# A change to a kernel

A Trainium2 kernel in raw Bass. Each change is traced through the code before it is run; then its result is given, and at the end why.

## The inputs

The reference program's inputs, by name, type and shape:

~~~text
x: float32 [32, 128, 128]
ctx_768: float32 [32, 128, 96]
mask_BxS_bk0: bool [32, 128]
L0_xattn_Wq: float32 [128, 128]
L0_xattn_Wkv: float32 [256, 96]
L0_ffn_router_w: float32 [128, 8]
L0_ffn_router_b: float32 [8]
L0_ffn_w1: float32 [8, 128, 256]
L0_ffn_b1: float32 [8, 256]
L0_ffn_w2: float32 [8, 256, 128]
L0_ffn_b2: float32 [8, 128]
L1_xattn_w_q: float32 [128, 1024]
L1_xattn_w_k: float32 [96, 1024]
L1_xattn_w_v: float32 [96, 1024]
L1_xattn_w_out: float32 [1024, 128]
L1_xattn_b_out: float32 [128]
L1_ffn_w_router: float32 [16, 128]
L1_ffn_gate_up_proj: float32 [16, 128, 512]
L1_ffn_down_proj: float32 [16, 256, 128]
L1_ffn_w_gate: float32 [256, 128]
L1_ffn_w_up: float32 [256, 128]
L1_ffn_w_down: float32 [128, 256]
~~~

## The kernel

This version passes the check below. Parts that the changes do not touch are left out, as marked.

~~~python
import numpy as np
import concourse.bass as bass
from concourse import mybir
from contextlib import ExitStack
F32 = mybir.dt.float32
BF16 = mybir.dt.bfloat16
I32 = mybir.dt.int32
U8 = mybir.dt.uint8
ALU = mybir.AluOpType
ACT = mybir.ActivationFunctionType
AX = mybir.AxisListType
NB = 32
P = 128
# ... lines 14 to 20 left out
CB = DC // 32
UC = NH * D1 // QH
E0, F0, CAP = 8, 256, 1280
E1, F1 = 16, 256
EPS = 1e-5
LAST = NB - 1
NQD = NB // QH
STEPS = range(-QH - 1, NB)
ROUNDS = tuple((n,) for n in range(NQD))
NROUNDS = NQD
# ... lines 31 to 173 left out
NT1, TILES1 = NB + E1, NB + E1 - 1
# ... lines 175 to 178 left out
ZROW = E0 * CAPS
RING = 8
SENT = DM + 2
# ... lines 182 to 184 left out
ZROW1 = E1 * CAP1
SURPLUS = TILES1 - NB
XRING, YSEMS, XSEMS = NB, 8, 6
DEEP = 4
BEHIND = 3
FIRST_SHARED, BETWEEN = 16, 9
# ... lines 191 to 203 left out
PADS_READY, TILES_READY = NROUNDS + NQD + 1, NROUNDS + NQD + 2
# ... lines 205 to 211 left out
def unit_order():
    order, b = [("batch", n) for n in range(FIRST_SHARED)], FIRST_SHARED
    for t in range(TILES1):
        order.append(("tile", t))
        if t % BETWEEN == BETWEEN - 1 and t < TILES1 - BETWEEN:
            order.append(("batch", b))
            b += 1
    return order + [("batch", n) for n in range(b, NB)]
UNITS = unit_order()
NUNITS = len(UNITS)
# ... lines 222 to 227 stand in the diff
    if i < OWN_BANKS:
        return shared_before(i)
    return i - 4 if i < OWN_BANKS + 2 else i - 2
def within(t, n):
    return not isinstance(t, int) or 0 <= t < n
def build(nc, a, out):
    ctx = ExitStack()
    with ctx:
        def sb(name, shape, dt=F32):
            return ctx.enter_context(nc.sbuf_tensor(name, shape, dt))
        def sem(name):
            return ctx.enter_context(nc.semaphore(name))
        rows = sb("rows", [P, NB, W1])
        x = rows[:, :, SENT:W1]
        qpadf = rows[:, :, 0:DM].rearrange("p (u j) n -> p u j n", j=QH)
        ident = sb("ident", [P, P])
# ... lines 244 to 273 left out
        with ExitStack() as front_only:
            def fsb(name, shape, dt=F32):
                return front_only.enter_context(nc.sbuf_tensor(name, shape, dt))
# ... lines 277 to 293 left out
        pT = [sb(f"pT{h}", [P, 2, QH, P]) for h in range(2)]
# ... lines 295 to 307 left out
        ones = sb("ones", [P, P], BF16)
        rw = [sb("rw0", [DM, E0]), sb("rw1", [DM, E1])]
        rb0 = sb("rb0", [P, E0])
        rev = sb("rev", [P, E1])
# ... lines 312 to 320 stand in the diff
        lg, wk, oh1, oh2, rk = [sb(n, RT) for n in ("lg", "wk", "oh1", "oh2", "rk")]
        selq1, rkq1 = sb("selq1", [P, QH, E1], BF16), sb("rkq1", [P, QH, E1])
        sumq1, selsum1 = sb("sumq1", [P, E1], BF16), sb("selsum1", [P, E1], BF16)
        ids = sb("ids", [P, NB], I32)
# ... lines 325 to 328 left out
        slots0 = sb("slots0", [P, 2, NB], I32)
        tiles0 = sb("tiles0", [1, 3, TABLE0], I32)
        slot = [slots0[:, 0, :], slots0[:, 1, :], sb("slot2", [P, NB], I32)]
# ... lines 332 to 335 left out
        ohq = rkf[:, 320:448].rearrange("p (k b e) -> p k b e", k=2, e=E0)
        selq = sb("selq", RQ, BF16)
        bestq = sb("bestq", [P, 2 * QH])
        slotf = sb("slotf", [P, 2, 2 * QH])
# ... lines 340 to 348 stand in the diff
        past_buf = sb("past", [1, TABLE0 * NCK])
        left, upto, within_t = [lgf[:, n * NCELL:(n + 1) * NCELL] for n in range(3)]
        cell, cells_of = lgf[:, 3 * NCELL:3 * NCELL + 1], lgf[0:1, 4 * NCELL:4 * NCELL + TABLE0]
        chunk_of, tile_row = [oh1f[0:1, n * TABLE0:(n + 1) * TABLE0] for n in range(2)]
# ... lines 353 to 360 left out
        sgs = [t[:, :, :] for t in sg] + [pT[1][:, r, 0:2, :] for r in range(2)]
# ... lines 362 to 369 left out
        results = [gu[:, 2 * g:2 * g + 2, :].rearrange("p e f -> p (e f)").rearrange("p (b d) -> p b d", b=GROUP) for g in range(4)]
# ... lines 371 to 373 left out
        buf0 = nc.dram_tensor("buf0", (ZROW, DM), F32, kind="Internal").ap()
        eo0 = nc.dram_tensor("eo0", (ZROW + P + TABLE0 * P, DM), F32, kind="Internal").ap()
        buf1 = nc.dram_tensor("buf1", (ZROW1 + SURPLUS * P, SENT), F32, kind="Internal").ap()
        results1 = nc.dram_tensor("results1", (P * NB, DM), F32, kind="Internal").ap()
        kept = nc.dram_tensor("kept", (NSPILL, P, NCH * P), F32, kind="Internal").ap()
        keptv = nc.dram_tensor("keptv", (NSPILL, 2, P, NH * (D1 + 1)), BF16, kind="Internal").ap()
# ... lines 380 to 383 left out
        jf = ctx.enter_context(nc.psum_tensor("jf", [P, 512], F32))
# ... lines 385 to 412 left out
        zeroed = [sem(f"zeroed{n}") for n in range(2)]
# ... lines 414 to 416 left out
        sel_ready, rank_ready, out_stored = sem("sel_ready"), sem("rank_ready"), sem("out_stored")
        summed = [sem(f"summed_{n}") for n in ("pool", "dve")]
        slots_ready = sem("slots_ready")
# ... lines 420 to 422 left out
        class Moe:
            def __init__(self, n):
# ... lines 425 to 440 left out
                self.sy_full = sem("sy_full")
                self.sy_done = sem("sy_done")
        M0, M1 = Moe(0), Moe(1)
# ... lines 444 to 468 left out
        with nc.Block(no_gpsimd_drain=True) as block:
            NLATER, NEXPERTS, NWEIGHTS, NPADS = 16 * 12, 16 * EPARTS, 16 * 6, 16 * QH
            @block.sync
            def _(sp):
                def batches(bs, done):
                    sp.dma_start(x[:, bs, :], a["x"][:, bs, :]).then_inc(done, 16)
# ... lines 475 to 489 left out
                def load(pairs, done):
                    for dst, name in pairs:
                        sp.dma_start(dst[(slice(None),) * len(dst.shape)], a[name]).then_inc(done, 16)
# ... lines 493 to 501 left out
                def background(b):
# ... lines 503 to 507 left out
                    if b in at_batches:
                        for buf, r, m in zeros[1][at_batches.index(b)::len(at_batches)]:
                            sp.dma_start(buf[r:r + m * P, :].rearrange("(p m) d -> p m d", p=P), zero[:, 0:m, :])\
                                .then_inc(zeroed[1], 16)
# ... lines 512 to 517 left out
                def keep_values(i):
                    p, flat = i % 2, "p c n -> p (c n)"
                    sp.wait_ge(L1.v_free, 2 * i + 2)
                    for part in range(2):
                        sp.dma_start(keptv[i, part], va1[p][part][:, :, :].rearrange(flat)).then_inc(L1.v_io[p], 16)
# ... lines 523 to 539 left out
                def spread_quad(n):
# ... lines 541 to 547 left out
                    for to, src, done in ((qpadfb, qTqb, qpadfb_in), (qpadf, qTq, qpadf_in)):
                        for j in range(QH):
                            sp.dma_start(to[j::QH, us, j, :], src[p][j::QH, :].rearrange("p (u n) -> p u n", u=QH))\
                                .then_inc(done[p], 16)
                for n in range(1, NQD):
# ... lines 553 to 562 left out
                    if n <= NFILLS:
                        for buf, r, m in zeros[0][n - 1::NFILLS]:
                            sp.dma_start(buf[r:r + m * P, :].rearrange("(p m) d -> p m d", p=P), zero[:, 0:m, 0:DM])\
                                .then_inc(zeroed[0], 16)
# ... lines 567 to 586 left out
                def row_of(way, registers, t, limit):
                    if t % 4 == 0:
                        sp.load(registers[t // 4 % 2], tiles0[0:1, way, t:t + 4])
                    return sp.snap(registers[t // 4 % 2][t % 4], min_val=0, max_val=limit)
                def fetch_tile(t):
# ... lines 592 to 596 left out
                    row = row_of(1, row_in, t, ZROW - P)
                    sp.dma_start(xs[t % X0], buf0[bass.ds(row, P), :]).then_inc(M0.xs_in[t % X0], 16)
                def store_tile(n):
# ... lines 600 to 604 left out
                    row = row_of(2, row_out, n, ZROW + TABLE0 * P)
                    sp.dma_start(eo0[bass.ds(row, P), :], ysb[n % Y0]).then_inc(M0.y_out[n % Y0], 16)
# ... lines 607 to 614 left out
                for b in range(1, NB):
                    if 2 <= b + 1 < NKV:
                        reload_values(b + 1)
                    if 2 <= b + 2 < NKV:
                        reload_keys(b + 2)
                    if NKV + 2 <= b + 1 < NB:
                        sp.wait_ge(L1.v_full, b)
                        ctx_batch(b + 1)
# ... lines 623 to 629 stand in the diff
                        sp.dma_start(buf1[bass.ds(row, P), :], zero[:, 0, :]).then_inc(zeroed[1], 16)
                def experts_down(k):
                    es = slice(k * E1 // EPARTS, (k + 1) * E1 // EPARTS)
                    if k == 0:
                        sp.wait_ge(L1.v_full, NB)
# ... lines 635 to 638 left out
                def fetch_sorted(t):
                    if t == 0:
                        sp.wait_ge(slots_ready, TILES_READY)
                        sp.wait_ge(zeroed[1], 16 * (NZERO[1] + E1))
# ... lines 643 to 646 left out
                    if t % 4 == 0:
                        sp.load(row_in[t // 4 % 2], trow[0:1, t:t + 4])
                    row = sp.snap(row_in[t // 4 % 2][t % 4], min_val=0, max_val=ZROW1 + SURPLUS * P - P)
                    sp.dma_start(xs1[t % XRING], buf1[bass.ds(row, P), :]).then_inc(M1.xs_in[t % XSEMS], 16)
                def fetch_results(g):
                    sp.dma_start(results[g], result_rows[:, g * GROUP:(g + 1) * GROUP, :]).then_inc(M0.xs_in[g], 16)
                def store_results(first, end):
                    g = first // GROUP
                    sp.dma_start(out[:, first:end, :], results[g][:, first - g * GROUP:end - g * GROUP, :]).then_inc(out_stored, 16)
# ... lines 656 to 658 left out
                for t in range(TILES1):
                    fetch_sorted(t)
                sp.wait_ge(M1.staged, TILES1)
                for r in range(YSEMS):
                    sp.wait_ge(M1.y_out[r], 16 * len(range(r, TILES1, YSEMS)))
                for g in (0, 2, 1, 3):
                    fetch_results(g)
                for n in range(4):
# ... lines 667 to 678 stand in the diff
            def _(pool):
                nc.gpsimd.memset(ones[:, :], 1.0).then_inc(const_done, 1)
                nc.gpsimd.memset(unit[:, :], 1.0).then_inc(const_done, 1)
                nc.gpsimd.memset(selsum1[:, :], 0.0).then_inc(const_done, 1)
                nc.gpsimd.memset(mhalf[:, :], -0.5).then_inc(masked, 1)
# ... lines 684 to 694 left out
                nc.gpsimd.memset(einv[:, :], float(np.exp(-1.0))).then_inc(vq_clear, 1)
                pool.wait_ge(vq_clear, 1)
                nc.gpsimd.memset(vq[0][:, :, :, D0:D0 + 1], 1.0).then_inc(const_done, 1)
                for p in range(2):
                    for part in range(2):
                        nc.gpsimd.memset(va1[p][part][:, :, D1:D1 + 1], 1.0 - part).then_inc(const_done, 1)
                def rstd_first(n):
                    c, done = slice(n * QH, (n + 1) * QH), 2 + 5 * (n - 1)
                    pool.wait_ge(mv1_done, first_stats((n + 1) * QH - 1))
                    nc.gpsimd.tensor_scalar(ve1[:, c], mv1[:, c, 1], EPS, None, ALU.add).then_inc(root1, 1)
                    pool.wait_ge(root1, done + 1)
                    nc.gpsimd.tensor_tensor(rp1[:, c], ve1[:, c], mhalf[:, c], ALU.pow).then_inc(root1, 1)
                    pool.wait_ge(root1, done + 2)
                    nc.gpsimd.tensor_tensor(rs1[:, c], rp1[:, c], mask[:, c], ALU.mult).then_inc(root1, 1)
                    pool.wait_ge(root1, done + 3)
                    nc.gpsimd.tensor_tensor(nb1[:, c], mv1[:, c, 0], rs1[:, c], ALU.mult).then_inc(root1, 1)
                    pool.wait_ge(root1, done + 4)
                    nc.gpsimd.tensor_scalar(nb1[:, c], nb1[:, c], -1.0, None, ALU.mult).then_inc(root1, 1)
                def rstd_second(n):
                    c = slice(n * QH, (n + 1) * QH)
                    pool.wait_ge(mv2_done, (n + 1) * QH)
                    nc.gpsimd.tensor_scalar(ve2[:, c], mv2[:, c, 1], EPS, None, ALU.add).then_inc(root2, 1)
# ... lines 717 to 719 left out
                    nc.gpsimd.tensor_tensor(nb2[:, c], mv2[:, c, 0], rs2[:, c], ALU.mult).then_inc(root2, 1)
                    pool.wait_ge(root2, 4 * n + 3)
                    nc.gpsimd.tensor_scalar(nb2[:, c], nb2[:, c], -1.0, None, ALU.mult).then_inc(root2, 1)
                def spread(b):
                    pool.wait_ge(j_free, J_USE["q", 0] + 1)
                    nc.gpsimd.tensor_tensor(qpadf[:, b, :, :], qTq[0][:, b * P:(b + 1) * P].unsqueeze(1).broadcast_to([P, QH, P]),
                                            hm4[:, :].unsqueeze(2).broadcast_to([P, QH, P]),
                                            ALU.mult).then_inc(qpadf_done, 1)
# ... lines 728 to 732 left out
                def scatter_front(r, b, k):
                    if (b, k) == (0, 0):
                        pool.wait_ge(zeroed[0], 16 * NZERO[0])
                    pool.wait_ge(xn2_done, b + 1)
                    pool.wait_ge(slots_ready, r + 1)
# ... lines 738 to 741 left out
                def front():
                    plan = scatters()
                    pool.wait_ge(ident_loaded, 16)
                    nc.gpsimd.tensor_copy(identb[:, :], ident[:, :]).then_inc(const_done, 1)
# ... lines 746 to 784 left out
                def store_tiles(first, end):
                    for n in range(first, end):
# ... lines 787 to 791 left out
                        row = pool.snap(row_out[n % 4], min_val=0, max_val=ZROW + TABLE0 * P)
                        nc.gpsimd.dma_start(eo0[bass.ds(row, P), :], ysb[n % Y0]).then_inc(M0.y_out[n % Y0], 16)
                def fetch(t):
# ... lines 795 to 799 left out
                    for k in range(2):
                        nc.gpsimd.indirect_dma_start(
                            out=gb[t % 4 * 2 + k][:, :], out_offset=None, in_=eo0[0:ZROW + P, :],
                            in_offset=bass.IndirectOffsetOnAxis(ap=slots0[:, k, t:t + 1], axis=0)).then_inc(e_in[t % 4][k], 16)
# ... lines 804 to 811 left out
                def attention():
# ... lines 813 to 820 left out
                    def bias(t):
                        pool.wait_ge(L1.xn_ready, t + 1)
                        nc.gpsimd.tensor_tensor(x[:, t, :], x[:, t, :], bo1[:, :], ALU.add).then_inc(L1.biased, 1)
                    def score(q):
                        c = slice(QH * q, QH * q + QH)
                        pool.wait_ge(sel_ready, NROUNDS + q + 1)
# ... lines 827 to 855 left out
                    def send(n):
                        if n % QH == 0:
                            pool.wait_ge(slots_ready, NROUNDS + n // QH + 1)
# ... lines 859 to 890 left out
                for n in range(TILES1):
                    pool.wait_ge(M1.sy_done, PLACE["tile", n] + 1)
# ... lines 893 to 898 left out
                for r in range(YSEMS):
                    pool.wait_ge(M1.y_out[r], 16 * len(range(r, TILES1, YSEMS)))
                for n in range(4):
                    g, bs, c = n // 2, slice(n * QH, (n + 1) * QH), slice(n % 2 * QH, n % 2 * QH + QH)
                    pool.wait_ge(M0.xs_in[g], 16 * (len(range(g, NT0, X0)) + 1))
                    nc.gpsimd.tensor_tensor(results[g][:, c, :], results[g][:, c, :], x[:, bs, :], ALU.add).then_inc(summed[0], 1)
                nc.gpsimd.dma_reset()
            @block.tensor
            def _(pe):
# ... lines 908 to 1010 left out
                def rank_front(r):
                    nb = len(round_batches(r))
                    flat = selq[:, 0:nb, :].rearrange("p b e -> p (b e)")
                    pe.wait_ge(sel_ready, r + 1)
# ... lines 1015 to 1026 left out
                def cells_across():
                    pe.wait_ge(cells_ready, 1)
                    pe.wait_ge(o_free, O_USE["cells"])
                    nc.tensor.matmul(of[0:1, 0:P], cell, ident[:, :], start=True, stop=True).then_inc(o_full, 1)
# ... lines 1031 to 1253 left out
                def turn(b):
# ... lines 1255 to 1269 left out
                    if ranked_at(b) is not None:
                        pe.wait_ge(sel_ready, NROUNDS + ranked_at(b) + 1)
# ... lines 1272 to 1318 left out
                def shared_gate(b):
                    i = PLACE["batch", b]
# ... lines 1321 to 1327 left out
                                                start=True, stop=True)
                    last.then_inc(M1.g_full, 1)
                def shared_down(b):
                    i = PLACE["batch", b]
                    if b < 2:
# ... lines 1333 to 1338 stand in the diff
                expert = [[pe.alloc_register(f"expert{k}{u}") for u in range(4)] for k in range(2)]
                def tile_across(t):
                    pe.wait_ge(M1.scaled, t + 1)
                    if t < 2:
                        pe.wait_ge(M1.sy_done, OWN_BANKS - 2 + t + 1)
                    need(pe, M1.xt_evac, t - 1)
                    nc.tensor.transpose(turned_bank[t % 2][:, 0:P], xs1[t % XRING][:, 0:DM], ident[:, :]).then_inc(M1.xt_full, 1)
                def tile_gate(t):
                    i = PLACE["tile", t]
# ... lines 1348 to 1354 left out
                def tile_down(t):
                    i = PLACE["tile", t]
                    if t == 0:
                        pe.wait_ge(slots_ready, TILES_READY)
                        pe.wait_ge(weights_loaded, NWEIGHTS + 16 * EPARTS)
                    if t % 4 == 0:
                        pe.load(expert[t // 4 % 2], tei[0:1, t:t + 4])
                    e = pe.snap(expert[t // 4 % 2][t % 4], min_val=0, max_val=E1 - 1)
                    pe.wait_ge(M1.sh_done, i + 1)
                    need(pe, M1.sy_done, down_before(i) + 1)
                    for c in range(2):
                        last = nc.tensor.matmul(unit_bank(i), hT1[i % DEEP][:, c, :], down1[:, bass.ds(e, 1), c, :].squeeze(1),
# ... lines 1367 to 1373 left out
                def last_rows():
                    pe.wait_ge(L1.xnF_ready, NB)
                    nc.tensor.transpose(M1p[:, 1, P:2 * P], rows[:, LAST, 0:DM], ident[:, :]).then_inc(L1.moved_full, 1)
                def drain():
# ... lines 1378 to 1406 left out
                    for i in range(6, NUNITS + BEHIND):
                        kind, n = unit_at(i + 3)
                        if kind == "tile":
                            tile_across(n)
                        kind, n = unit_at(i)
                        if kind == "tile":
# ... lines 1413 to 1418 stand in the diff
                        else:
                            shared_down(n)
                def last_ranks():
                    pe.wait_ge(sel_ready, NROUNDS + NQD)
                    rank_rows(of[:, 0:QH * E1])
# ... lines 1424 to 1429 stand in the diff
                        if t == 0:
                            pe.wait_ge(tiles_ready, 1)
                        if t % 4 == 0:
                            pe.load(expert0[t // 4 % 3], tiles0[0:1, 0, t:t + 4])
                        pe.wait_ge(M0.xs_in[t % X0], 16 * (t // X0 + 1))
                        need(pe, M0.xt_evac, t - 1)
                        nc.tensor.transpose(xt_bank[t % 2][:, 0:P], xs[t % X0], ident[:, :]).then_inc(M0.xt_full, 1)
# ... lines 1437 to 1448 left out
                    if within(t - 4, NT0):
                        n = t - 4
                        e = pe.snap(expert0[n // 4 % 3][n % 4], min_val=0, max_val=E0 - 1)
# ... lines 1452 to 1456 left out
                        for f in range(2):
                            last = nc.tensor.matmul(st_bank[n % 2][:, 0:DM], hT1[n % DEEP][:, f, :],
                                                    w2r[:, bass.ds(e, 1), f, :].squeeze(1), start=(f == 0), stop=(f == 1))
# ... lines 1460 to 1502 left out
            def _(act):
                for dst, name, done in ((wk0, "wk0", k_loaded), (mask8, "mask", mask_loaded), (ident, "ident", ident_loaded),
                                        (wq0, "wq0", q_loaded), (hm4, "hm4", q_loaded), (wv0, "wv0", q_loaded)):
                    act.dma_start(dst[(slice(None),) * len(dst.shape)], a[name]).then_inc(done, 16)
                act.wait_ge(masked, 1)
                nc.scalar.activation(table[:, :], mhalf[:, 0:1], ACT.Exp)
                def norm_first(b):
# ... lines 1510 to 1513 left out
                    nc.scalar.activation(xq[n % 2][:, b % QH, :], x[:, b, :], ACT.Identity, bias=nb1[:, b:b + 1],
                                         scale=rs1[:, b:b + 1]).then_inc(xq_done, 1)
                def norm_second(t):
                    act.wait_ge(root2, 4 * (t // QH + 1))
                    nc.scalar.activation(xna0[:, t, :], x[:, t, :], ACT.Identity, bias=nb2[:, t:t + 1],
                                         scale=rs2[:, t:t + 1]).then_inc(xn2_done, 1)
# ... lines 1520 to 1546 left out
                def exponential_front(b, half):
                    act.wait_ge(sf_full, 4 * b + 2 * half + 2)
                    nc.scalar.activation(pTf[b % 2][:, 8 * half:8 * half + 8, :], sf[:, 2 * half:2 * half + 2, :],
                                         ACT.Exp, scale=D0 ** -0.5).then_inc(expf_done, 1)
# ... lines 1551 to 1559 left out
                def take_rows(n):
                    if rows_beside(n):
                        act.wait_ge(j_full, J_USE["rT", n] + 1)
                        nc.scalar.copy(xrTq[:, :], jf[:, :]).then_inc(j_free, 1)
# ... lines 1564 to 1700 left out
                def high_half(b, h):
                    act.wait_ge(L1.exp_done, 2 * b + h + 1)
                    act.wait_ge(L1.pv_full, 4 * (b - 1) + 2 * h + 2)
                    nc.scalar.copy(ph[h][:, :, :, :], pT[h][:, :, :, :]).then_inc(L1.ph_done[h], 1)
# ... lines 1705 to 1709 left out
                expert = [[act.alloc_register(f"staged{k}{u}") for u in range(4)] for k in range(2)]
                def stage_weights(t):
                    if t == 0:
                        act.wait_ge(slots_ready, TILES_READY)
                        act.wait_ge(experts_loaded, NEXPERTS)
                    if t % 4 == 0:
                        act.load(expert[t // 4 % 2], tei[0:1, t:t + 4])
                    e = act.snap(expert[t // 4 % 2][t % 4], min_val=0, max_val=E1 - 1)
# ... lines 1718 to 1723 stand in the diff
                        act.wait_ge(M1.g_full, PLACE["tile", t - DEEP] + 1)
                    nc.scalar.copy(xsT1[t % DEEP], turned_bank[t % 2][:, 0:P]).then_inc(M1.xt_evac, 1)
                def drain():
                    exponential(LAST, 0)
                    take("oT0", LAST - 1)
# ... lines 1729 to 1741 left out
                    nc.scalar.copy(xnFT[:, LAST, :], M1p[:, 1, P:2 * P]).then_inc(L1.moved_done, 1)
                    for i in range(3, NUNITS):
                        kind, n = unit_at(i + 3)
                        if kind == "tile":
                            take_turned(n)
# ... lines 1747 to 1752 stand in the diff
                        need(act, M0.h_full, t - DEEP + 1)
                        nc.scalar.copy(xsT0[t % DEEP], xt_bank[t % 2][:, 0:P]).then_inc(M0.xt_evac, 1)
                    if within(t - 2, NT0):
                        n = t - 2
                        act.wait_ge(M0.h_full, n + 1)
# ... lines 1758 to 1787 left out
            def _(dve):
# ... lines 1789 to 1811 left out
                def link(ins):
                    chain[0] += 1
                    ins.then_inc(rt, 1)
                    dve.wait_ge(rt, chain[0])
                def largest(src, best, nb):
                    tt = nc.vector.tensor_tensor
                    link(nc.vector.reduce_max(best, src, AX.X))
                    link(tt(wkq[:, 0:nb, :], src, best.unsqueeze(2).broadcast_to([P, nb, E0]), ALU.is_equal))
                def first_of(oh, nb):
                    tt, rv = nc.vector.tensor_tensor, rev[:, 0:E0].unsqueeze(1).broadcast_to([P, nb, E0])
# ... lines 1822 to 1842 left out
                def end_second(r):
                    nb = len(round_batches(r))
                    first_of(ohq[:, 1, 0:nb, :], nb)
                    nc.vector.tensor_tensor(selq[:, 0:nb, :], ohq[:, 0, 0:nb, :], ohq[:, 1, 0:nb, :], ALU.add)\
                        .then_inc(sel_ready, 1)
# ... lines 1848 to 1856 left out
                def take_ranks(r):
                    nb, tt = len(round_batches(r)), nc.vector.tensor_tensor
# ... lines 1859 to 1868 left out
                def make_slots(r):
                    bs = round_batches(r)
                    nb, c, tt = len(bs), slice(bs[0], bs[-1] + 1), nc.vector.tensor_tensor
# ... lines 1872 to 1875 left out
                    nc.vector.tensor_scalar(slots0[:, :, c], slotf[:, :, 0:nb], float(ZROW), None, ALU.add)\
                        .then_inc(slots_ready, 1)
                def number_cells():
# ... lines 1879 to 1881 left out
                    nc.vector.reduce_sum(cell, within_t, AX.X).then_inc(cells_ready, 1)
                def list_tiles():
                    ts, stt = nc.vector.tensor_scalar, nc.vector.scalar_tensor_tensor
# ... lines 1885 to 1891 left out
                    stt(tiles0[0:1, 0, :], chunk_of, -float(E0), cells_of, ALU.mult, ALU.add).then_inc(tiles_ready, 1)
                    link(ts(chunk_of, chunk_of, float(P - E0 * CAPS), None, ALU.mult))
                    link(stt(tile_row, cells_of, float(CAPS), chunk_of, ALU.mult, ALU.add))
                    ts(tiles0[0:1, 1, :], tile_row, 0.0, None, ALU.add).then_inc(tiles_ready, 1)
# ... lines 1896 to 1898 left out
                    ts(tiles0[0:1, 2, :], tile_row, 0.0, None, ALU.add).then_inc(tiles_ready, 1)
                def count_chosen(r):
                    nb, tt = len(round_batches(r)), nc.vector.tensor_tensor
# ... lines 1902 to 1914 left out
                def add_front(n):
                    dve.wait_ge(j_free, J_USE["oT", n] + 1)
                    nc.vector.tensor_tensor(x[:, n, :], x[:, n, :], o0[:, :], ALU.add).then_inc(xf_done, 1)
# ... lines 1918 to 1930 left out
                def normal_pair(t):
# ... lines 1932 to 1935 left out
                    for b in range(t, t + 2):
                        nc.vector.tensor_scalar(xq[0][:, b, :], x[:, b, :], mv1[:, b, 0:1], rs1[:, b:b + 1],
                                                ALU.subtract, ALU.mult).then_inc(xq_done, 1)
                def spread_coarse(b):
# ... lines 1940 to 1942 left out
                    nc.vector.tensor_tensor(qpadfb[:, b, :, :], jf[:, b * P:(b + 1) * P].unsqueeze(1).broadcast_to([P, QH, P]),
                                            hm4[:, :].unsqueeze(2).broadcast_to([P, QH, P]), ALU.mult).then_inc(qpadfb_done, 1)
                def front():
                    nc.vector.memset(qpadfb[:, QH:2 * QH, :, :], 0.0).then_inc(qpad_clear, 1)
                    nc.vector.memset(qpadf[:, QH:2 * QH, :, :], 0.0).then_inc(qpad_clear, 1)
                    for t in (0, 2):
                        stats_of(t, t + 2)
                        dve.wait_ge(mv1_done, first_stats(t + 1))
                        nc.vector.tensor_scalar(ve1[:, t:t + 2], mv1[:, t:t + 2, 1], EPS, None, ALU.add).then_inc(mv1_done, 1)
# ... lines 1952 to 2023 left out
                def high_half(b, h):
# ... lines 2025 to 2027 left out
                    nc.vector.tensor_copy(ph[h][:, :, :, :], pT[h][:, :, :, :]).then_inc(L1.ph_done[h], 1)
                def half_max(b, h):
                    dve.wait_ge(L1.m_full, 2 * b + h + 1)
                    need(dve, L1.c_full, b - 1)
                    nc.vector.reduce_max(cmx1[b % 2][:, :].rearrange("p (r k) -> p r k", r=2)[:, :, 4 * h:4 * h + 4],
                                         M1p[:, :, :].rearrange("p r (c k) -> p r c k", c=4), AX.X).then_inc(L1.max_done, 1)
# ... lines 2034 to 2049 left out
                def combine_with(t, k):
                    dve.wait_ge(e_in[t % 4][k], 16 * (t // 4 + 1))
                    need(dve, e_used, 2 * t + k)
                    nc.vector.scalar_tensor_tensor(x[:, t, :], gb[t % 4 * 2 + k][:, :], wt[k][:, t:t + 1],
                                                   x[:, t, :], ALU.mult, ALU.add).then_inc(e_used, 1)
# ... lines 2055 to 2060 left out
                def aggregate_before(t):
                    link(nc.vector.bn_aggr(mvA[:, t, :], stA[t % 2][:, :]))
                    nc.vector.tensor_scalar(veA[:, t:t + 1], mvA[:, t, 1:2], EPS, None, ALU.add).then_inc(L1.veA_done, 1)
                def normal_before(t):
# ... lines 2065 to 2067 left out
                    nc.vector.tensor_scalar(xn[t % 2][:, :], x[:, t, :], mvA[:, t, 0:1], rsA[:, t:t + 1],
                                            ALU.subtract, ALU.mult).then_inc(L1.xn_ready, 1)
# ... lines 2070 to 2072 left out
                def aggregate_after(n):
                    link(nc.vector.bn_aggr(mvF[:, n, :], stF[n % 2][:, :]))
                    nc.vector.tensor_scalar(veF[:, n:n + 1], mvF[:, n, 1:2], EPS, None, ALU.add).then_inc(L1.veF_done, 1)
                def normal_after(n):
                    dve.wait_ge(L1.rsF_done, n + 1)
                    nc.vector.tensor_scalar(rows[:, n, 0:DM], x[:, n, :], mvF[:, n, 0:1], rstd[:, n:n + 1],
                                            ALU.subtract, ALU.mult).then_inc(L1.xnF_ready, 1)
                def choose_expert(q):
                    tt, c, w = nc.vector.tensor_tensor, slice(QH * q, QH * q + QH), wk[:, 0:QH, :]
# ... lines 2082 to 2088 left out
                    nc.vector.tensor_scalar(selq1[:, :, :], oh1[:, c, :], 1.0, None, ALU.mult).then_inc(sel_ready, 1)
                def make_slots1(q, ranks):
                    tt, c, w = nc.vector.tensor_tensor, slice(QH * q, QH * q + QH), wk[:, 0:QH, :]
# ... lines 2092 to 2097 left out
                    nc.vector.tensor_scalar(slot[2][:, c], v3[:, c], 0.0, None, ALU.add).then_inc(slots_ready, 1)
                def keep_ranks(q):
                    tt, c = nc.vector.tensor_tensor, slice(QH * q, QH * q + QH)
# ... lines 2101 to 2172 left out
                def product(i):
                    dve.wait_ge(M1.sg_done, i + 1)
                    need(dve, M1.sy_full, i - DEEP + 1)
                    nc.vector.tensor_tensor(hT1[i % DEEP], sgs[i % DEEP],
                                            gs_bank[shared_slot(i)][:, 2 * P:4 * P].rearrange("p (c n) -> p c n", c=2),
                                            ALU.mult).then_inc(M1.sh_done, 1)
                def scale(t):
                    dve.wait_ge(M1.xs_in[t % XSEMS], 16 * (t // XSEMS + 1))
                    nc.vector.tensor_scalar(xs1[t % XRING][:, 0:DM], xs1[t % XRING][:, 0:DM],
                                            xs1[t % XRING][:, SCORE:SCORE + 1], None, ALU.mult).then_inc(M1.scaled, 1)
                def add_shared(b):
                    i = PLACE["batch", b]
                    dve.wait_ge(M1.sy_full, i + 1)
                    nc.vector.tensor_tensor(x[:, b, :], x[:, b, :], unit_bank(i), ALU.add).then_inc(M1.sy_done, 1)
                def keep_output(t):
                    i = PLACE["tile", t]
                    dve.wait_ge(M1.sy_full, i + 1)
                    nc.vector.tensor_copy(xs1[t % XRING][:, 0:DM], unit_bank(i)).then_inc(M1.sy_done, 1)
                def last_sum(b):
# ... lines 2192 to 2206 stand in the diff
                    if part == 0:
                        dve.wait_ge(L1.lg_done, LAST)
                        link(nc.vector.reduce_max(v1[:, c], lg[:, c, :], AX.X))
                        link(tt(w, lg[:, c, :], v1[:, c].unsqueeze(2).broadcast_to([P, QH - 1, E1]), ALU.is_equal))
                        link(tt(w, w, rv, ALU.mult))
                    else:
                        link(nc.vector.reduce_max(bestq[:, 0:QH - 1], w, AX.X))
                        link(tt(oh1[:, c, :], rv, bestq[:, 0:QH - 1].unsqueeze(2).broadcast_to([P, QH - 1, E1]), ALU.is_equal))
                        link(nc.vector.tensor_scalar(selq1[:, 0:QH - 1, :], oh1[:, c, :], 1.0, None, ALU.mult))
                def choose_last():
                    ts, best, top = nc.vector.tensor_scalar, bestq[:, QH - 1:QH], v1[:, LAST:NB]
                    logits = M1p[:, 1, 2 * P + 2 * E1:2 * P + 3 * E1]
                    dve.wait_ge(L1.moved_full, MOVED1[LAST + 1] + 4)
                    link(nc.vector.reduce_max(top, logits, AX.X))
                    link(nc.vector.scalar_tensor_tensor(wk[:, QH - 1, :], logits, top, rev[:, :], ALU.is_equal, ALU.mult))
                    link(nc.vector.reduce_max(best, wk[:, QH - 1, :], AX.X))
                    ts(selq1[:, QH - 1, :], rev[:, :], best, None, ALU.is_equal).then_inc(sel_ready, 1)
                    link(ts(oh1[:, LAST, :], rev[:, :], best, None, ALU.is_equal))
                def drain():
# ... lines 2226 to 2246 left out
                    choose_three(0)
                    normal_after(LAST)
                    add_shared(0)
                    choose_three(1)
                    choose_last()
# ... lines 2252 to 2263 stand in the diff
                        elif kind == "tile":
                            keep_output(n)
                        elif i < NUNITS + BEHIND - 2:
# ... lines 2267 to 2275 stand in the diff
                    make_slots1(NQD - 1, of[:, 0:QH * E1].rearrange("p (b e) -> p b e", e=E1))
                    product(3)
                    add_shared(1)
                    nc.vector.tensor_tensor(padrow[:, :], jf[0:1, 0:E1], region1[0:1, :], ALU.add).then_inc(slots_ready, 1)
                    link(ts(padded[:, :], jf[:, 0:E1], P / 2 - 0.5, ROUND_UP, ALU.add, ALU.add))
                    link(ts(padded[:, :], padded[:, :], ROUND_UP, None, ALU.subtract))
# ... lines 2282 to 2303 stand in the diff
                        dve.wait_ge(odds_done, 2)
                        link(ts(v3[:, :], v4[:, :], 1.0, None, ALU.add))
                    elif step == 1:
                        link(nc.vector.reciprocal(wt[0][:, :], v3[:, :]))
                        link(tt(wt[1][:, :], v4[:, :], wt[0][:, :], ALU.mult))
                    else:
                        cs = slice(2 * step - 4, 2 * step - 2)
                        nc.vector.scalar_tensor_tensor(sel1[:, cs, :], ident[:, cs].unsqueeze(2).broadcast_to([P, 2, P]), -1.0,
                                                       ident[:, D1 + cs.start:D1 + cs.stop].unsqueeze(2).broadcast_to([P, 2, P]),
                                                       ALU.mult, ALU.subtract).then_inc(selector_set, 1)
                expert0 = [[dve.alloc_register(f"staged0{k}{u}") for u in range(4)] for k in range(4)]
                def expert_of(t):
                    return dve.snap(expert0[t // 4 % 4][t % 4], min_val=0, max_val=E0 - 1)
                def stage_first(t):
# ... lines 2318 to 2321 left out
                    if t % 4 == 0:
                        dve.load(expert0[t // 4 % 4], tiles0[0:1, 0, t:t + 4])
                    e = expert_of(t)
                    need(dve, M0.h_done, t - DEEP + 1)
                    nc.vector.tensor_copy(stage0[t % DEEP], w1r[:, bass.ds(e, 1), :].squeeze(1)).then_inc(M0.staged, 1)
                def body(t):
                    if t + 2 < NT0:
                        stage_first(t + 2)
                    if within(t - 4, NT0):
# ... lines 2331 to 2334 left out
                        tt(ysb[n % Y0], st_bank[n % 2][:, 0:DM], b2r[:, bass.ds(e, 1), :].squeeze(1), ALU.add)\
# ... lines 2336 to 2366 left out
                tt(v3[:, :], v1[:, :], v2[:, :], ALU.subtract).then_inc(odds_done, 1)
# ... lines 2368 to 2381 left out
def kernel(x, ctx_768, mask_BxS_bk0, L0_xattn_Wq, L0_xattn_Wkv, L0_ffn_router_w, L0_ffn_router_b, L0_ffn_w1,
# ... lines 2383 to 2387 left out
    def lay(v):
        return np.ascontiguousarray(v)
    x = np.asarray(x)
    hm = np.zeros((P, QH), np.float32)
    pad = np.zeros((P, ZR, SENT), np.float32)
# ... lines 2393 to 2396 left out
    heads_inside = np.arange(P).reshape(QH, QH, D0).transpose(0, 2, 1).reshape(P)
    arrays = {
        "x": lay(x.transpose(1, 0, 2)),
        "ctxT": lay(ctx),
        "mask": lay(np.asarray(mask_BxS_bk0).T),
        "wq0": lay(np.asarray(L0_xattn_Wq).T[:, heads_inside]),
        "wk0": lay(np.asarray(L0_xattn_Wkv)[:DM].T[:, heads_inside]),
        "wv0": lay(np.asarray(L0_xattn_Wkv)[DM:].T),
        "wq1": lay(np.asarray(L1_xattn_w_q)),
        "ctxP": lay(np.tile(ctx.reshape(CB, 32, NB, P).transpose(1, 2, 0, 3), (QH, 1, 1, 1))),
        "wk1": lay(np.asarray(L1_xattn_w_k).reshape(CB, 32, QH, UC).transpose(2, 1, 0, 3).reshape(P, CB, UC)),
        "wv1": lay(np.asarray(L1_xattn_w_v).reshape(CB, 32, QH, UC).transpose(2, 1, 0, 3).reshape(P, CB, UC)),
        "wo1": lay(np.asarray(L1_xattn_w_out).reshape(NCH, P, DM).transpose(1, 0, 2)),
        "wk96": lay(np.asarray(L1_xattn_w_k).reshape(DC, NCH, P)),
        "wv96": lay(np.asarray(L1_xattn_w_v).reshape(DC, NCH, P)),
        "bo1": lay(np.broadcast_to(np.asarray(L1_xattn_b_out), (P, DM))),
        "ident": np.eye(P, dtype=np.float32),
        "hm4": hm,
        "tri": np.triu(np.ones((P, P), np.float32), 1),
        "rw0": lay(np.asarray(L0_ffn_router_w)),
        "rw1": lay(np.asarray(L1_ffn_w_router).T),
        "rb0": lay(np.broadcast_to(np.asarray(L0_ffn_router_b), (P, E0))),
        "rev": lay(np.broadcast_to(E1 - np.arange(E1, dtype=np.float32), (P, E1))),
        "base0": lay(np.broadcast_to(CAPS * np.arange(E0, dtype=np.float32) - ZROW, (P, E0))),
        "region1": lay(np.broadcast_to(CAP1 * np.arange(E1, dtype=np.float32), (P, E1))),
# ... lines 2422 to 2428 stand in the diff
        "dn": lay(np.asarray(L1_ffn_down_proj).reshape(E1, 2, P, DM).transpose(2, 0, 1, 3)),
        "wgu": lay(np.concatenate([np.asarray(L1_ffn_w_gate).T, np.asarray(L1_ffn_w_up).T], 1)),
        "wdn": lay(np.asarray(L1_ffn_w_down).T.reshape(2, P, DM).transpose(1, 0, 2)),
        "zero": pad,
        "w1": lay(np.concatenate([np.asarray(L0_ffn_w1).transpose(1, 0, 2),
                                  np.asarray(L0_ffn_b1).reshape(E0, 2, P).transpose(2, 0, 1)], 2)),
        "w2": lay(np.asarray(L0_ffn_w2).reshape(E0, 2, P, DM).transpose(2, 0, 1, 3)),
        "b2": lay(np.broadcast_to(np.asarray(L0_ffn_b2)[None], (P, E0, DM))),
    }
    nc = bacc.Bacc("TRN2", target_bir_lowering=False, num_devices=1)
    a = {n: nc.dram_tensor(f"in_{n}", v.shape, mybir.dt.from_np(v.dtype), kind="ExternalInput").ap()
         for n, v in arrays.items()}
    out = nc.dram_tensor("out", (P, NB, DM), F32, kind="ExternalOutput").ap()
    build(nc, a, out)
    r = run(nc, [{f"in_{n}": v for n, v in arrays.items()}], core_ids=[0])
    return r.results[0]["out"].transpose(1, 0, 2)
~~~

## The check

Each version is built for the chip and then run in the instruction-level simulator with its race detector on. The run must end, and the outputs must be finite and agree with the reference within bounds. A version can fail by a data race, a semaphore race, a deadlock, NaN or inf, wrong values, a read of memory that it has not written, or a refusal by the build. The simulator fills memory that was never written with NaN and refuses most reads of bytes that still belong to an earlier tile. The race detector takes semaphore waits and drains, with what follows from them, as order. Queue order serves between TensorE's matmuls and transposes, except in the row-tile case below; on another engine it does not order a compute instruction's write after an earlier compute instruction's read, whatever the distance. It also counts as data races, when nothing orders them, two engines on one PSUM bank and 32-partition quadrant, reads included; two matmuls from different row tiles of one tiling mode into one bank and quadrant; and two Pool instructions in which different Q7 cores both read or both write the same 16 partitions, the cores being counted from each operand's start partition. A wait on an engine's compute instruction covers its earlier compute instructions. Most reads of SBUF or PSUM bytes last written under another tensor's name are refused, padding included.

## Change 1, to the kernel above

~~~diff
--- before.py
+++ after.py
@@ -222,6 +222,11 @@
 PLACE = {u: i for i, u in enumerate(UNITS)}
 GROUP = NB // 4
 OWN_BANKS = FIRST_SHARED - 8
+AHEAD = 6
+FIRST_SCALE = FIRST_SHARED - 4
+PADS_SP = 10
+def scaled_at(i):
+    return [t for t in range(TILES1) if max(PLACE["tile", t] - AHEAD, FIRST_SCALE + (t + 1) // 2) == i]
 def unit_at(i):
     return UNITS[i] if i < NUNITS else ("none", 0)
 def down_before(i):
@@ -312,9 +317,9 @@
         base0 = sb("base0", [P, E0])
         region1 = sb("region1", [P, E1])
         past1, padrow = sb("past1", [P, E1]), sb("padrow", [1, E1], I32)
-        trowf, trow = sb("trowf", [1, NT1]), sb("trow", [1, NT1], I32)
+        trowf, trow = sb("trowf", [P, 1]), sb("trow", [1, NT1], I32)
         cellc = sb("cellc", [P, NCELL + 1 + NCK])
-        rowno = sb("rowno", [P, NT1])
+        rowno = sb("rowno", [P, 1])
         tiota = sb("tiota", [1, TABLE0])
         unit = sb("unit", [P, NCELL])
         RT = [P, NB, E1]
@@ -340,9 +345,7 @@
         sumq, selsum = sb("sumq", [P, E0], BF16), sb("selsum", [P, E0], BF16)
         padded, upto1 = sb("padded", [P, E1]), sb("upto1", [P, E1 + 1])
         end1 = upto1[:, 1:E1 + 1]
-        tile_past = pT[0][0:1, :, :, :].rearrange("p r c n -> p (r c n)")[:, 0:NT1 * E1]\
-            .rearrange("p (t e) -> p t e", e=E1)
-        tef = sb("tef", [1, NT1])
+        tile_past, tile_at = sb("tile_past", [P, E1]), sb("tile_at", [P, 2])
         tei = sb("tei", [1, NT1], I32)
         zero = sb("zero", [P, ZR, SENT])
         lgf, oh1f = [t[:, :, :].rearrange("p b e -> p (b e)") for t in (lg, oh1)]
@@ -623,7 +626,7 @@
                     background(b - LIGHT)
                 def pad_experts():
                     sp.wait_ge(slots_ready, PADS_READY)
-                    for e in range(E1):
+                    for e in range(PADS_SP):
                         if e % 4 == 0:
                             sp.load(row_out[e // 4 % 2], padrow[0:1, e:e + 4])
                         row = sp.snap(row_out[e // 4 % 2][e % 4], min_val=0, max_val=ZROW1 - P)
@@ -667,12 +670,13 @@
                     sp.wait_ge(summed[0], n + 1)
                     store_results(n * QH, (n + 1) * QH)
                     if n == 1:
-                        sp.wait_ge(summed[1], 1)
+                        sp.wait_ge(summed[1], 2)
                         store_results(2 * GROUP, 3 * GROUP)
-                sp.wait_ge(summed[1], 2)
-                store_results(3 * GROUP, NB - 2)
+                    if n == 2:
+                        sp.wait_ge(summed[1], 4)
+                        store_results(3 * GROUP, NB - 2)
                 for b in (NB - 2, NB - 1):
-                    sp.wait_ge(summed[1], 3 + b - NB + 2)
+                    sp.wait_ge(summed[1], 5 + b - NB + 2)
                     store_results(b, b + 1)
                 sp.wait_ge(out_stored, 16 * 8)
             @block.gpsimd
@@ -1333,6 +1337,8 @@
                         pe.wait_ge(L1.pj_free[1 - b], BANK_USES[1 - b])
                     pe.wait_ge(M1.sh_done, i + 1)
                     need(pe, M1.sy_done, down_before(i) + 1)
+                    if i == OWN_BANKS - 1:
+                        pe.wait_ge(slots_ready, TILES_READY)
                     for c in range(2):
                         last = nc.tensor.matmul(unit_bank(i), hT1[i % DEEP][:, c, :], wdn[:, c, :], start=(c == 0), stop=(c == 1))
                     last.then_inc(M1.sy_full, 1)
@@ -1413,6 +1419,8 @@
                             tile_gate(n)
                         elif kind == "batch":
                             shared_gate(n)
+                        if i == 7:
+                            places_across()
                         kind, n = unit_at(i - BEHIND)
                         if kind == "tile":
                             tile_down(n)
@@ -1424,6 +1432,11 @@
                     for j in range(QH):
                         nc.tensor.matmul(jf[:, 0:E1], ones[:, :], selq1[:, j, :], start=(j == 0), stop=False)
                     nc.tensor.matmul(jf[:, 0:E1], ones[:, :], selsum1[:, :], start=False, stop=True).then_inc(rank_ready, 1)
+                def places_across():
+                    pe.wait_ge(sel_ready, NROUNDS + NQD + 1)
+                    for k in range(2):
+                        last = nc.tensor.transpose(jf[0:1, k * P:(k + 1) * P], tile_at[:, k:k + 1], ident[:, :])
+                    last.then_inc(rank_ready, 1)
                 expert0 = [[pe.alloc_register(f"expert0{k}{u}") for u in range(4)] for k in range(3)]
                 def body(t):
                     if t < NT0:
@@ -1718,6 +1731,15 @@
                     if t >= DEEP:
                         act.wait_ge(M1.g_full, PLACE["tile", t - DEEP] + 1)
                     nc.scalar.copy(stage[t % DEEP], gu[:, bass.ds(e, 1), :].squeeze(1)).then_inc(M1.staged, 1)
+                pad_at = [act.alloc_register(f"pad_at{u}") for u in range(E1 - PADS_SP)]
+                def pad_expert(e):
+                    k = e - PADS_SP
+                    if k == 0:
+                        act.wait_ge(slots_ready, PADS_READY)
+                    if k % 2 == 0:
+                        act.load(pad_at[k:k + 2], padrow[0:1, e:e + 2])
+                    row = act.snap(pad_at[k], min_val=0, max_val=ZROW1 - P)
+                    nc.scalar.dma_start(buf1[bass.ds(row, P), :], zero[:, 0, :]).then_inc(zeroed[1], 16)
                 def take_turned(t):
                     act.wait_ge(M1.xt_full, t + 1)
                     if t >= DEEP:
@@ -1747,6 +1769,9 @@
                         unit_gate(i)
                         if kind == "tile":
                             stage_weights(n)
+                        if 4 <= i <= 6:
+                            pad_expert(PADS_SP + 2 * (i - 4))
+                            pad_expert(PADS_SP + 2 * (i - 4) + 1)
                 def body(t):
                     if t < NT0:
                         act.wait_ge(M0.xt_full, t + 1)
@@ -2192,15 +2217,16 @@
                     i = PLACE["batch", b]
                     dve.wait_ge(M1.sy_full, i + 1)
                     nc.vector.tensor_tensor(results[3][:, b - 3 * GROUP, :], x[:, b, :], unit_bank(i), ALU.add).then_inc(summed[1], 1)
-                def add_results():
-                    tt, r2, r3 = nc.vector.tensor_tensor, results[2], results[3]
-                    done = slice(3 * GROUP, NB - 2)
-                    for g in (2, 3):
+                def add_results(part):
+                    tt, h = nc.vector.tensor_tensor, GROUP // 2
+                    g, c = 2 + part // 2, part % 2 * h
+                    if c == 0:
                         dve.wait_ge(M0.xs_in[g], 16 * (len(range(g, NT0, X0)) + 1))
-                        if g == 2:
-                            tt(r2, r2, x[:, 2 * GROUP:3 * GROUP, :], ALU.add).then_inc(summed[1], 1)
-                    link(tt(x[:, NB - 2:NB, :], x[:, NB - 2:NB, :], r3[:, GROUP - 2:GROUP, :], ALU.add))
-                    tt(r3[:, 0:GROUP - 2, :], r3[:, 0:GROUP - 2, :], x[:, done, :], ALU.add).then_inc(summed[1], 1)
+                    if part == 3:
+                        link(tt(x[:, NB - 2:NB, :], x[:, NB - 2:NB, :], results[3][:, GROUP - 2:GROUP, :], ALU.add))
+                        h -= 2
+                    r, b = results[g][:, c:c + h, :], g * GROUP + c
+                    tt(r, r, x[:, b:b + h, :], ALU.add).then_inc(summed[1], 1)
                 def choose_three(part):
                     tt, c, w = nc.vector.tensor_tensor, slice(NB - QH, LAST), wk[:, 0:QH - 1, :]
                     rv = rev[:, :].unsqueeze(1).broadcast_to([P, QH - 1, E1])
@@ -2252,12 +2278,12 @@
                     product(2)
                     expert_slots()
                     for i in range(4, NUNITS + BEHIND):
-                        if 4 <= i <= 12:
-                            tile_experts(i - 4)
                         if i < NUNITS:
                             product(i)
-                        if i == NUNITS + BEHIND - 2:
-                            add_results()
+                        if i == 5:
+                            list_places()
+                        if NUNITS - 3 <= i <= NUNITS:
+                            add_results(i - NUNITS + 3)
                         kind, n = unit_at(i - BEHIND)
                         if i < 2 * BEHIND:
                             pass
@@ -2267,9 +2293,8 @@
                             add_shared(n)
                         else:
                             last_sum(n)
-                        kind, n = unit_at(i + 4)
-                        if kind == "tile":
-                            scale(n)
+                        for t in scaled_at(i):
+                            scale(t)
                 def expert_slots():
                     ts = nc.vector.tensor_scalar
                     dve.wait_ge(rank_ready, 1)
@@ -2282,22 +2307,19 @@
                     add_shared(2)
                     link(nc.vector.tensor_tensor_scan(end1, unit[:, 0:E1], padded[:, :], 0.0, ALU.mult, ALU.add))
                     link(ts(past1[:, :], padded[:, :], -1.0, float(CAP1), ALU.mult, ALU.add))
-                def tile_experts(step):
-                    ts, n = slice(step % 2 * (NT1 // 2), (step % 2 + 1) * (NT1 // 2)), NT1 // 2
-                    if step < 2:
-                        link(nc.vector.tensor_tensor(tile_past[:, ts, :],
-                                                     rowno[0:1, ts].unsqueeze(2).broadcast_to([1, n, E1]),
-                                                     end1[0:1, :].unsqueeze(1).broadcast_to([1, n, E1]), ALU.is_ge))
-                    elif step < 4:
-                        link(nc.vector.reduce_sum(tef[:, ts], tile_past[:, ts, :], AX.X))
-                    elif step < 6:
-                        link(nc.vector.tensor_tensor(tile_past[:, ts, :], tile_past[:, ts, :],
-                                                     past1[0:1, :].unsqueeze(1).broadcast_to([1, n, E1]), ALU.mult))
-                    elif step < 8:
-                        link(nc.vector.reduce_sum(trowf[:, ts], tile_past[:, ts, :], AX.X))
-                    else:
-                        nc.vector.tensor_tensor(trow[:, :], trowf[:, :], rowno[0:1, :], ALU.add)
-                        nc.vector.tensor_scalar(tei[:, :], tef[:, :], float(E1 - 1), None, ALU.min).then_inc(slots_ready, 1)
+                    tile_places()
+                def tile_places():
+                    ts, tt = nc.vector.tensor_scalar, nc.vector.tensor_tensor
+                    link(ts(tile_past[:, :], end1, rowno[:, 0:1], None, ALU.is_le))
+                    link(nc.vector.reduce_sum(tile_at[:, 0:1], tile_past[:, :], AX.X))
+                    link(tt(tile_past[:, :], tile_past[:, :], past1[:, :], ALU.mult))
+                    link(nc.vector.reduce_sum(trowf[:, 0:1], tile_past[:, :], AX.X))
+                    ts(tile_at[:, 1:2], trowf[:, 0:1], rowno[:, 0:1], 1.0 / P, ALU.add, ALU.mult).then_inc(sel_ready, 1)
+                def list_places():
+                    ts = nc.vector.tensor_scalar
+                    dve.wait_ge(rank_ready, 2)
+                    ts(trow[:, :], jf[0:1, P:P + NT1], float(P), None, ALU.mult)
+                    ts(tei[:, :], jf[0:1, 0:NT1], float(E1 - 1), None, ALU.min).then_inc(slots_ready, 1)
                 tt, ts = nc.vector.tensor_tensor, nc.vector.tensor_scalar
                 def first_weights(step):
                     if step == 0:
@@ -2422,7 +2444,7 @@
         "cellc": lay(np.concatenate([np.broadcast_to(P * (np.arange(NCELL, dtype=np.float32) // E0 + 1), (P, NCELL)),
                                      np.arange(P, dtype=np.float32)[:, None],
                                      np.broadcast_to(E0 * np.arange(1, NCK + 1, dtype=np.float32), (P, NCK))], 1)),
-        "rowno": lay(np.broadcast_to(P * np.arange(NT1, dtype=np.float32), (P, NT1))),
+        "rowno": lay((P * np.arange(P, dtype=np.float32))[:, None]),
         "tiota": np.arange(TABLE0, dtype=np.float32)[None],
         "ids": lay((NB * np.arange(P)[:, None] + np.arange(NB)[None]).astype(np.int32)),
         "gu": lay(np.asarray(L1_ffn_gate_up_proj).transpose(1, 0, 2)),
~~~

### Trace

1. Hunks in order.
 - Constants: AHEAD=6, FIRST_SCALE=12, PADS_SP=10, `scaled_at`.
 - SBUF: trowf [P,1], rowno [P,1], new tile_past [P,E1] and tile_at [P,2]; tef removed.
 - SP: pads for e<10 only; output waits on summed[1] become 2, 4, 5, 6.
 - PE: shared_down at i=7 waits slots_ready TILES_READY; `places_across` at i=7 writes jf and increments rank_ready.
 - ACT: `pad_expert` for e=10..15 at i=4..6, increments zeroed[1].
 - DVE: add_results split into four parts at i=NUNITS-3..NUNITS; tile_experts replaced by tile_places and list_places; scale rescheduled.
 - Host: rowno is P*arange(P) as a column.

2. Unit numbers. TILES1 = 32+16-1 = 47. Batches 0..15 take places 0..15. Tiles start at 16, with batches 16..19 after t=8, 17, 26, 35 (t=44 fails `t < 38`), at places 25, 35, 45, 55. Tile 46 is at 66. Batches 20..31 take places 67..78. NUNITS=79.

3. Pads. Does the split lose a count? SP issues 10, ACT 6, so zeroed[1] still gets E1=16 increments of 16, and `sp.wait_ge(zeroed[1], 16 * (NZERO[1] + E1))` asks for the whole printed total. ACT loads padrow[10:12], [12:14], [14:16] after slots_ready 17 = 8+8+1, which the padrow add posts. Each pair has its own registers, and the DMA is a plain HWDGE one. The load of `zero` is waited for in lines left out; the chain from `pool.wait_ge(zeroed[0], ...)` through scatter, gather and combine to slots_ready comes after DMAs that read it. Nothing wrong is shown.

4. Could ACT's wait deadlock? DVE reaches padrow after product(3) and add_shared(1). ACT runs unit_gate(3) at i=3 and unit_gate(4) before the pad at i=4. PE's earlier downs do not depend on pads. No cycle appears in the printed code.

5. tile_places. `is_le` of end1 against rowno per partition is the former rowno >= end1. padded, end1 and past1 exist on all partitions, since jf is a ones-matmul over P. Each step is linked; tile_at column 0 is linked and column 1 posts sel_ready. The count before that is 8 rounds + 7 choose_expert + 1 choose_last = 16, so PE's 17 is met only by this instruction. The division by 128 and later multiplication are exact powers of two. rowno's shape matches its [P,1] host array; its load wait is in lines left out.

6. places_across. Two fp32 transposes put [1,128] rows at jf columns 0..255; neither accumulates. Does it overwrite jf while DVE reads it? Those reads are linked or precede sel_ready 17. Then DVE at i=5 waits rank_ready 2: last_ranks gives 1, places the second. PE reaches i=7 after gate(7) and down(3). DVE has posted products through 5 and sums through 2 by then, so no printed wait asks for more. The exact `shared_before` lines are left out. Reuse of jf as a unit bank is guarded at i == OWN_BANKS-1 = 7 by the TILES_READY wait; `tile_across` waits 7 and 8 on sy_done, matching banks 6 and 7.

7. list_places writes trow without an increment, then tei with slots_ready 18. A wait on the second covers the first.

8. scale. scaled_at gives t=0 at 12, t=1 and 2 at 13, t=3 and 4 at 14, t=5 at 15, t=6 at 16, and t=46 at 60. The order is increasing and every tile appears. PE's tile_across(t) at place-3 comes later and waits M1.scaled. For t=32, i is 45, and ring slot 0's tile was kept at i=19. That closes.

9. add_results. The parts run at `NUNITS - 3 <= i <= NUNITS`: i=76, 77, 78, 79 give parts 0, 1, 2, 3. Within a trip the call stands before the `add_shared(n)` of unit i-3. Is each x complete when it is read?
 - Part 0 reads batches 16..19; the last, at place 55, was added at i=58.
 - Part 1 reads 20..23; batch 23 (place 70) was added at i=73.
 - Part 2 reads 24..27; batch 27 (place 74) was added at i=77, the trip before.
 - Part 3: c=4, h becomes 2, b=28, so it reads x[:, 28:30]. Batch 28 (place 75) was added at i=78. Batch 29 is at place 76, so its add_shared runs at i=79, after part 3 in the same trip.
 The old call stood at i = NUNITS+BEHIND-2 = 80, after batch 29's sum.

10. Consequence of the order in step 9. At i=79 DVE issues `tt(r, r, x[:, b:b + h, :], ALU.add)`, reading x[:,29,:], then `add_shared(29)`, which writes x[:,29,:]. Is there order between them? add_shared has one wait, `dve.wait_ge(M1.sy_full, i + 1)` with i=76. That increment comes from PE's down of unit 76, which depends on product(76) and older sums, not on part 3. part 3 posts summed[1], on which DVE does not wait. The check does not accept queue order on DVE for a write after a read, so this is an unordered pair on every schedule. The value is also wrong: results[3] row 5 misses batch 29's shared output, and `store_results(3 * GROUP, NB - 2)` sends it to out.

11. Part 2 has a related weakness. add_shared(27) writes x[:,27,:] at i=77; part 2 reads it at i=78 after product(78) and a wait on xs_in[3], neither of which evidently follows that write. The Trainium skill's VectorE page says the drain between Vector instructions does not make a same-engine read after write safe. In the old code the link before the r3 sum covered this. Part 3's own link covers batch 28.

12. SP counts: four parts make summed[1] 1..4 and the last sums 5 and 6, matching the waits. last_sum runs at i=80 and 81 for batches 30 and 31, whose x was linked in part 3. That side is consistent.

13. Ranking. Step 10 gives both an unordered read and write of x[:,29,:] and a finite wrong output for batch 29. The race detector works during the run, ahead of the final comparison, so a data race is the forecast; wrong values would be next.

Verdict before the run: it fails with a data race (chance of passing: 4 in 100).

### Result

The version failed with a data race.

~~~text
RaceCondition: Single-core race (core 0)
READ(rows) without proper synchronization with prior op WRITE(rows) which is DVE instruction #1749, but this READ is only synchronized with DVE instructions through #1746.
Prior Instruction I-25472 : DVE TensorTensor wait:S[sy_full]>=74 out=[dt.float32@rows_set+6838:[[8256, 128], [1, 128]]] in=[dt.float32@rows_set+6838:[[8256, 128], [1, 128]], dt.float32@sf_set+1024:[[2048, 128], [1, 128]]] op=AluOpType.add  update:S[sy_done]++1
Current Instruction I-25483 : DVE TensorTensor wait:S[xs_in03]>=208 out=[dt.float32@gu_set+3072:[[8192, 128], [1, 512]]] in=[dt.float32@gu_set+3072:[[8192, 128], [1, 512]], dt.float32@rows_set+6322:[[8256, 128], [258, 4], [1, 128]]] op=AluOpType.add  update:S[summed_dve]++1
~~~

## Trying a fix

Step 11: rows_set+6322 is part 2 reading batches 24 to 27. Writer #1749, sy_full>=74, is add_shared(26); coverage ends at #1746, so batches 26 and 27 both lack order. Step 10's part 3 precedes add_shared(29). Each part needs a sy_done wait, and part 3 a later trip.

~~~diff
--- before.py
+++ after.py
@@ -2227,4 +2227,5 @@
                         h -= 2
                     r, b = results[g][:, c:c + h, :], g * GROUP + c
+                    dve.wait_ge(M1.sy_done, PLACE["batch", b + h - 1] + 1)
                     tt(r, r, x[:, b:b + h, :], ALU.add).then_inc(summed[1], 1)
                 def choose_three(part):
@@ -2283,6 +2284,6 @@
                         if i == 5:
                             list_places()
-                        if NUNITS - 3 <= i <= NUNITS:
-                            add_results(i - NUNITS + 3)
+                        if NUNITS - 2 <= i <= NUNITS + 1:
+                            add_results(i - NUNITS + 2)
                         kind, n = unit_at(i - BEHIND)
                         if i < 2 * BEHIND:
~~~

The parts now run at i = 77 to 80 and wait for sy_done 56, 71, 75 and 77. Batch 29 posts 77 at i = 79, before part 3 at 80, so no wait asks for a later DVE instruction. Part 3 still precedes last_sum(30), and summed[1] still posts four parts before counts 5 and 6. The remaining risk is a fault in code left out that the first race hid. Chance of passing: 90 in 100.

The patched version passed the check.

The run confirms, in the simulator and not on a chip, that the parts are ordered after their sums. The patch cures the fault. The cause's "Each part needs a sy_done wait" is too wide: parts 0 and 1 are already ordered through PE's `need(pe, M1.sy_done, down_before(i) + 1)`, and part 3's own `link`, which at i = 80 stands after add_shared(29), covers batches 28 and 29. By the printed code only part 2 needs the wait, and part 3 needs only the later trip (not run). Given up is one trip of the earlier start. The wait and the shift were not tested separately.

## Why change 1 failed

The rule is the check's: issue order on DVE does not order a read after a write, so the reader needs a completion wait or an explicit drain that covers the last writer of its whole slice. In the passing kernel the call came late, at i = 80, and `link` before the r3 sum supplied that wait.

On a chip the named pair has several Vector instructions between, and the Trainium skill's VectorE page measured one intervening op as enough; but part 3 reading x[:,29,:] before its sum loses that output there too (not run).

The trace in hindsight. The forecast was right, though the pair ranked first was not the one reported. Step 11 decided it: part 2 reads with no wait on the sums. It names batch 27, while the message names batch 26, which is equally unordered; the trace left it out. Step 10's pair on x[:,29,:] stands in the code but comes one trip later, so it was not run; the patched version has it no longer. The pass settles, for the simulator, the doubts on pads, places_across and the scale schedule. Step 3 on `zero`, step 5 on the rowno load and step 6 on `shared_before` rested on left-out lines.

To carry over. When a late sum is split and moved earlier in a software pipeline, find for each part the last writer of every slice it reads, and the wait that covers that writer by that trip, whether directly, by a link, or through another engine's wait, not only the trip in which the writer was issued.
